# A change to a kernel

A Trainium2 kernel in raw Bass. Each change is traced through the code before it is run; then its result is given, and at the end why.

## The inputs

From the reference program:

~~~python
kernel_name = 'mk_recurrent_d1_jaxref_r8_6585af'
_drawn_inputs = setup_inputs
def setup_inputs(seed: int=0):
    np.random.seed(seed)
    _w = jnp.asarray
    def _L0_attn_setup():
        import jax, jax.numpy as jnp
        import numpy as np
        B, N, D_MODEL, H, D_HEAD = (1, 256, 128, 16, 64)
        A0, A1, LIM = (1.0, 1.0, 1.0)
        def _fastmax_causal_p1(q, k, v):
            qn = jnp.max(jnp.linalg.norm(q, axis=-1), axis=-1)[..., None, None]
            kn = jnp.max(jnp.linalg.norm(k, axis=-1), axis=-1)[..., None, None]
            q = LIM * q / qn
            k = LIM * k / kn
            n = q.shape[2]
            kv = jnp.cumsum(k[..., :, None] * v[..., None, :], axis=2)
            num = A0 * jnp.cumsum(v, axis=2) + A1 * jnp.einsum('bhnd,bhnde->bhne', q, kv)
            ksum = jnp.cumsum(k, axis=2)
            den = A0 * jnp.arange(1, n + 1, dtype=q.dtype) + A1 * jnp.einsum('bhnd,bhnd->bhn', q, ksum)
            return num / den[..., None]
        key = jax.random.key(seed)
        ks = jax.random.split(key, 6)
        s = 1.0 / np.sqrt(D_MODEL).astype(np.float32)
        return {'X': jax.random.normal(ks[0], (B, N, D_MODEL), jnp.float32), 'Wq': jax.random.normal(ks[1], (H * D_HEAD, D_MODEL), jnp.float32) * s, 'Wk': jax.random.normal(ks[2], (H * D_HEAD, D_MODEL), jnp.float32) * s, 'Wv': jax.random.normal(ks[3], (H * D_HEAD, D_MODEL), jnp.float32) * s, 'Wo': jax.random.normal(ks[4], (D_MODEL, H * D_HEAD), jnp.float32) * s, 'bo': jnp.zeros((D_MODEL,), jnp.float32)}
    _L0_attn_in = _L0_attn_setup()
    def _L0_ffn_setup():
        import jax, jax.numpy as jnp
        import numpy as np
        DIM = 128
        HIDDEN = 384
        SCALE = 1.0 / 127.0
        def _dequant(w_int, dtype):
            return w_int.astype(dtype) * jnp.asarray(SCALE, dtype)
        key = jax.random.key(seed)
        k_x, k_g, k_u, k_d = jax.random.split(key, 4)
        x = jax.random.normal(k_x, (4, 256, DIM), dtype=jnp.float32)
        w_gate = jax.random.randint(k_g, (HIDDEN, DIM), -127, 128, dtype=jnp.int32)
        w_up = jax.random.randint(k_u, (HIDDEN, DIM), -127, 128, dtype=jnp.int32)
        w_down = jax.random.randint(k_d, (DIM, HIDDEN), -127, 128, dtype=jnp.int32)
        return {'x': x, 'w_gate': w_gate, 'w_up': w_up, 'w_down': w_down}
    _L0_ffn_in = _L0_ffn_setup()
    _d = {'L0_attn_X': _L0_attn_in['X'], 'L0_attn_Wq': _L0_attn_in['Wq'], 'L0_attn_Wk': _L0_attn_in['Wk'], 'L0_attn_Wv': _L0_attn_in['Wv'], 'L0_attn_Wo': _L0_attn_in['Wo'], 'L0_attn_bo': _L0_attn_in['bo'], 'L0_ffn_w_gate': _L0_ffn_in['w_gate'], 'L0_ffn_w_up': _L0_ffn_in['w_up'], 'L0_ffn_w_down': _L0_ffn_in['w_down']}
    _x0 = _d['L0_attn_X']
    _d['L0_attn_X'] = jax.random.normal(jax.random.fold_in(jax.random.key(seed), 1), (16, 512, 128), dtype=_x0.dtype)
    del _x0
    return _d
def setup_inputs(seed=0):
    import zlib
    import numpy as np
    out = dict(_drawn_inputs(seed))
    spreads = {'L0_attn_bo': (0.0, 0.1)}
    factors = {}
    for name, (base, spread) in spreads.items():
        noise = np.random.default_rng([zlib.crc32(name.encode()), seed]).standard_normal(out[name].shape)
        drawn = base * np.exp(spread * noise) if base else spread * noise
        out[name] = jnp.asarray(drawn.astype(out[name].dtype))
    for name, factor in factors.items():
        out[name] = (out[name] * factor).astype(out[name].dtype)
    return out
~~~

## The kernel

This version passes the check below. Parts that the changes do not touch are left out, as marked.

~~~python
from contextlib import ExitStack
import concourse.bass as bass
from concourse import mybir
ALU = mybir.AluOpType
ACT = mybir.ActivationFunctionType
AX = mybir.AxisListType
F32 = mybir.dt.float32
F32R = mybir.dt.float32r
F16 = mybir.dt.float16
I32 = mybir.dt.int32
P = 128
DH = 64
VE = DH + 1
LN_EPS = 1e-5
DEQUANT = 1.0 / 127.0
X_SCALE = 64.0
V_LOG = 9
V_SCALE = 2.0 ** V_LOG
W_SCALE = 256.0
def build(nc, X, WqT, WkT, WvT, WoT, bo, WgT, WuT, WdT, out):
    NB, N, D = X.shape
    HD = WqT.shape[1]
    FF = WgT.shape[1]
    C = N // P
    NP = HD // P
    NF = FF // P
    assert D == P and N == C * P and C == 4 and NP == 8 and NF == 3
    x_dram = X.rearrange("b (c p) d -> b p c d", p=P)
    out_dram = out.rearrange("b (c p) d -> b p c d", p=P)
    with ExitStack() as ctx:
        def sb(name, shape, dt=F32):
            return ctx.enter_context(nc.sbuf_tensor(name, shape, dt))
        def pb(name):
            return ctx.enter_context(nc.psum_tensor(name, [P, 512], F32))
        def sem(name):
            return ctx.enter_context(nc.semaphore(name))
# ... lines 37 to 86 left out
        xn = sb("xn", [P, C, D])
        xr_hi = sb("xr_hi", [P, N], F32R)
        xr_lo = sb("xr_lo", [P, N], F32R)
        xh_hi = sb("xh_hi", [P, N], F16)
        xh_lo = sb("xh_lo", [P, N], F16)
# ... lines 92 to 126 left out
        b_oT = pb("b_oT")
        b_x = pb("b_x")
        b_y = pb("b_y")
        def o_bank(i):
            return b_s[i][:, 0:4 * VE].rearrange("p (c h e) -> p c h e", c=2, h=2)
# ... lines 132 to 136 left out
        ffn_in = sem("ffn_in")
        wo_in = sem("wo_in")
        x_loaded = sem("x_loaded")
        out_stored = sem("out_stored")
        scale_step = sem("scale_step")
        row_sq_ps = sem("row_sq_ps")
        wv_sq_ready = sem("wv_sq_ready")
        ones_r_ready = sem("ones_r_ready")
        diag_ready = sem("diag_ready")
        down_ps = sem("down_ps")
        wv_scaled = sem("wv_scaled")
        ffn_scaled = sem("ffn_scaled")
        wo_scaled = sem("wo_scaled")
        wq_hi_ready = sem("wq_hi_ready")
        wq_lo_ready = sem("wq_lo_ready")
        wk_hi_ready = sem("wk_hi_ready")
        wk_lo_ready = sem("wk_lo_ready")
        wv_hi_ready = sem("wv_hi_ready")
        wv_lo_ready = sem("wv_lo_ready")
        ffn_hi_ready = sem("ffn_hi_ready")
        ffn_lo_ready = sem("ffn_lo_ready")
        wo_hi_ready = sem("wo_hi_ready")
        wo_lo_ready = sem("wo_lo_ready")
        v_pad_ready = sem("v_pad_ready")
        fill_ready = sem("fill_ready")
        pool_const = sem("pool_const")
        zero_fill = sem("zero_fill")
        stats_done = sem("stats_done")
        moment_step = sem("moment_step")
        mean_ready = sem("mean_ready")
        var_ready = sem("var_ready")
        rstd_ready = sem("rstd_ready")
        xn_ready = sem("xn_ready")
        xnT_ps = sem("xnT_ps")
        xr_hi_ready = sem("xr_hi_ready")
        xh_hi_ready = sem("xh_hi_ready")
        x_lo_ready = sem("x_lo_ready")
        x_res_ready = sem("x_res_ready")
        q_ps = sem("q_ps")
        q_ready = sem("q_ready")
        q_sq_ready = sem("q_sq_ready")
        k_ps = sem("k_ps")
        k_ready = sem("k_ready")
        k_sq_ready = sem("k_sq_ready")
        v_ps = sem("v_ps")
        v_hi_ready = sem("v_hi_ready")
        v_lo_ready = sem("v_lo_ready")
        v1_ready = sem("v1_ready")
        v_sum_a = sem("v_sum_a")
        v_sum_ready = sem("v_sum_ready")
        sum_hi_ready = sem("sum_hi_ready")
        sum_lo_ready = sem("sum_lo_ready")
        norms_ps = sem("norms_ps")
        norm_max_ready = sem("norm_max_ready")
        norm_cols_ready = sem("norm_cols_ready")
        nb_ready = sem("nb_ready")
        norm_sq_ready = sem("norm_sq_ready")
        norm_inv_ready = sem("norm_inv_ready")
        q_norm_ready = sem("q_norm_ready")
        k_tok_ps = sem("k_tok_ps")
        k_tok_ready = sem("k_tok_ready")
        state_ps = sem("state_ps")
        state_part = sem("state_part")
        scores_ps = sem("scores_ps")
        weights_ready = sem("weights_ready")
        w16_hi0_ready = sem("w16_hi0_ready")
        w16_hi1_ready = sem("w16_hi1_ready")
        w16_lo0_ready = sem("w16_lo0_ready")
        w16_lo1_ready = sem("w16_lo1_ready")
        o_ps = sem("o_ps")
        rden_ready = sem("rden_ready")
        o_ready = sem("o_ready")
        oT_ps = sem("oT_ps")
# ... lines 210 to 224 left out
        def some(count):
            return not isinstance(count, int) or count > 0
        def batches(eng, body):
            body(0, True, False)
            with eng.Fori(1, NB - 1) as b:
                body(b, False, False)
            body(NB - 1, False, True)
        block = ctx.enter_context(nc.Block())
        @block.sync
        def _(sp):
            def load_x(b):
                sp.dma_start(x_in[:, :, :], x_dram[b]).then_inc(x_loaded, 16)
            def store(b):
                sp.wait_ge(out_ready, b + 1)
                sp.dma_start(out_dram[b], out_sb[:, :, :]).then_inc(out_stored, 16)
# ... lines 240 to 247 left out
            sp.dma_start(bo_col[:, :], bo.rearrange("(p o) -> p o", o=1)).then_inc(wo_in, 16)
            def body(b, first, last):
                if not first:
                    store(b - 1)
                if not last:
                    sp.wait_ge(x_res_ready, b + 1)
                    sp.wait_ge(xn_ready, b + 1)
                    load_x(b + 1)
# ... lines 256 to 259 left out
        def _(pool):
# ... lines 261 to 283 left out
            def ln_rstd_of(b):
                pool.wait_ge(var_ready, b + 1)
                pool.tensor_tensor(ln_rstd[:, :], ln_var[:, :], minus_half[:, :], ALU.pow).then_inc(rstd_ready, 1)
            def value_sums(n):
                pool.wait_ge(v1_ready, n + 1)
                if some(n):
                    pool.wait_ge(sum_hi_ready, n)
                    pool.wait_ge(sum_lo_ready, n)
                pool.tensor_tensor(v_sum[:, 0], v1[:, 0], v1[:, 1], ALU.add).then_inc(v_sum_a, 1)
                pool.wait_ge(v_sum_a, n + 1)
                pool.tensor_tensor(v_sum[:, 1], v_sum[:, 0], v1[:, 2], ALU.add).then_inc(v_sum_ready, 1)
            def value_sums_lo(n):
                pool.wait_ge(sum_hi_ready, n + 1)
                if some(n):
                    pool.wait_ge(o_ps, 2 * n)
                pool.tensor_tensor(sum_lo[:, :, :, :], v_sum[:, :, :, :], sum_hi[:, :, :, :], ALU.subtract)\
                    .then_inc(sum_lo_ready, 1)
            def weights_lo0(u):
                pool.wait_ge(w16_hi0_ready, u + 1)
                if some(2 * u):
                    pool.wait_ge(o_ps, 2 * u)
                pool.tensor_tensor(w_lo[:, 0], weights[:, 0], w_hi[:, 0], ALU.subtract).then_inc(w16_lo0_ready, 1)
            def invert_norms(n):
                pool.wait_ge(norm_sq_ready, n + 1)
                if some(n):
                    pool.wait_ge(q_norm_ready, n)
                pool.tensor_tensor(norm_inv[:, :], norm_sq[:, :], minus_half[:, 0:2], ALU.pow)\
                    .then_inc(norm_inv_ready, 1)
            def values_lo(n, par):
                pool.wait_ge(v_hi_ready, n + 1)
                pool.wait_ge(v1_ready, n + 1)
                if some(2 * n - 2):
                    pool.wait_ge(o_ps, 2 * n - 2)
                pool.tensor_tensor(v_lo[:, par, :, :, 0:DH].rearrange("p c h e -> p (c h) e"),
                                   v1[:, :, :, 0:DH].rearrange("p c h e -> p (c h) e"),
                                   v_hi[:, par, :, :, 0:DH].rearrange("p c h e -> p (c h) e"),
                                   ALU.subtract).then_inc(v_lo_ready, 1)
            pool.wait_ge(pool_const, 16)
            pool.wait_ge(fill_ready, 2)
# ... lines 323 to 328 left out
            for i, (lo, w, hi) in enumerate((
                    (wg_p[1][:, :], wg[:, :], wg_p[0][:, :]), (wu_p[1][:, :], wu[:, :], wu_p[0][:, :]),
                    (wd_p[1][:, :, :], wd[:, :, :], wd_p[0][:, :, :]))):
                pool.wait_ge(ffn_hi_ready, i + 1)
                pool.tensor_tensor(lo, w, hi.bitcast(F32), ALU.subtract).then_inc(ffn_lo_ready, 1)
            pool.wait_ge(pool_const, 18)
            pool.wait_ge(v_pad_ready, 3)
# ... lines 336 to 338 left out
            value_sums_lo(0)
            def body(b, first, last):
                for t in range(NP):
                    u = b * NP + t
                    weights_lo0(u)
                    if t == 5 and not last:
                        ln_rstd_of(b + 1)
                    if not (last and t == NP - 1):
                        value_sums(u + 1)
                        invert_norms(u + 1)
                        values_lo(u + 1, (t + 1) % 2)
                        value_sums_lo(u + 1)
            batches(pool, body)
        @block.tensor
        def _(pe):
            def split_product(out_ps, stationary, moving, start=True, stop=True):
                (s_hi, s_lo), (m_hi, m_lo) = stationary, moving
                pe.matmul(out_ps, s_hi, m_hi, start=start, stop=False, skip_group_check=True)
                pe.matmul(out_ps, s_hi, m_lo, start=False, stop=False, skip_group_check=True)
                return pe.matmul(out_ps, s_lo, m_hi, start=False, stop=stop, skip_group_check=True)
            def tile(parts, t):
                return [w[:, t * P:(t + 1) * P] for w in parts]
            xr = (xr_hi[:, :], xr_lo[:, :])
            def qk_weights(half):
                pe.wait_ge(wq_hi_ready, half)
                pe.wait_ge(wq_lo_ready, half)
                pe.wait_ge(wk_hi_ready, half)
                pe.wait_ge(wk_lo_ready, half)
            def v_weights(half):
                pe.wait_ge(wv_hi_ready, half)
                pe.wait_ge(wv_lo_ready, half)
            def ffn_weights(count):
                pe.wait_ge(ffn_hi_ready, count)
                pe.wait_ge(ffn_lo_ready, count)
            def project_qk(n, t):
                if some(n):
                    pe.wait_ge(norm_sq_ready, n)
                    pe.wait_ge(q_ready, n)
                split_product(b_q[:, :], tile(wq_p, t), xr).then_inc(q_ps, 1)
                if some(n):
                    pe.wait_ge(k_tok_ready, n)
                split_product(b_k[:, :], tile(wk_p, t), xr).then_inc(k_ps, 1)
            def project_v(n, t):
                if some(6 * n):
                    pe.wait_ge(state_part, 6 * n)
                for c in range(C):
                    mm = split_product(b_v[:, c * P:(c + 1) * P], tile((xh_hi, xh_lo), c), tile(wv_p, t))
                mm.then_inc(v_ps, 1)
            def norms(n):
                pe.wait_ge(q_ready, n + 1)
                pe.wait_ge(q_sq_ready, n + 1)
                for g in range(2):
                    pe.matmul(b_q[32 * g:32 * g + 32, 0:N // 2], head_sum[:, :],
                              q_sq[:, g * (N // 2):(g + 1) * (N // 2)], start=True, stop=True)
                pe.wait_ge(k_sq_ready, n + 1)
                for g in range(2, 4):
                    mm = pe.matmul(b_q[32 * g:32 * g + 32, 0:N // 2], head_sum[:, :],
                                   k_sq[:, (g - 2) * (N // 2):(g - 1) * (N // 2)], start=True, stop=True)
                mm.then_inc(norms_ps, 1)
            def keys_by_token(n):
                pe.wait_ge(k_ready, n + 1)
                pe.wait_ge(k_sq_ready, n + 1)
                for c in range(3):
                    mm = pe.transpose(b_k[:, c * P:(c + 1) * P], kT[:, c * P:(c + 1) * P], ident[:, :])
                mm.then_inc(k_tok_ps, 1)
            def states(n):
                pe.wait_ge(k_tok_ready, n + 1)
                pe.wait_ge(v1_ready, n + 1)
                for c in range(3):
                    for h in range(2):
                        mm = pe.matmul(st_ps[h * DH:(h + 1) * DH, c], k_tok[:, c, h * DH:(h + 1) * DH],
                                       v1[:, c, h, :], start=True, stop=True)
                mm.then_inc(state_ps, 1)
            def spread_norms(n):
                pe.wait_ge(norm_cols_ready, n + 1)
                pe.matmul(nb_ps, head_rows[:, :], norm_cols[:, :], start=True, stop=True).then_inc(nb_ready, 1)
            def scores(u):
                pe.wait_ge(q_norm_ready, u + 1)
                pe.wait_ge(k_ready, u + 1)
                if some(2 * u):
                    pe.wait_ge(o_ready, 2 * u)
                for h in range(2):
                    for c in range(C):
                        rows = slice(h * DH, (h + 1) * DH)
                        mm = pe.matmul(b_s[h][:, c * P:(c + 1) * P], kT[rows, c * P:(c + 1) * P],
                                       q_norm[rows, c * P:(c + 1) * P], start=True, stop=True)
                    mm.then_inc(scores_ps, 1)
            def attend_sums(u, par):
                pe.wait_ge(weights_ready, 2 * u + 2)
                pe.wait_ge(v_hi_ready, u + 1)
                pe.wait_ge(v_lo_ready, u + 1)
                pe.wait_ge(sum_lo_ready, u + 1)
                pe.matmul(o_bank(0)[:, 1], w_ones[:, :], v_hi[:, par, 0], start=True, stop=False,
                          skip_group_check=True)
                pe.matmul(o_bank(0)[:, 1], w_ones[:, :], v_lo[:, par, 0], start=False, stop=False,
                          skip_group_check=True)
                pe.matmul(o_bank(1), w_ones[:, :], sum_hi[:, :, :, :], start=True, stop=False,
# ... lines 436 to 438 left out
            def attend_states(u):
                pe.wait_ge(state_part, 6 * (u + 1))
                for c in range(1, C):
                    pe.matmul(o_bank(c // 2)[:, c % 2], q_norm[:, c * P:(c + 1) * P], state[:, c - 1],
                              start=False, stop=False, skip_group_check=True)
            def attend_own(u, par):
                pe.wait_ge(w16_lo0_ready, u + 1)
                pe.wait_ge(w16_lo1_ready, u + 1)
                for i in range(2):
                    for c in range(2 * i, 2 * i + 2):
                        for h in range(2):
                            mm = split_product(o_bank(i)[:, c % 2, h], (w_hi[:, h, c], w_lo[:, h, c]),
                                               (v_hi[:, par, c, h, :], v_lo[:, par, c, h, :]), start=False)
                    mm.then_inc(o_ps, 1)
            def turn_outputs(u):
                pe.wait_ge(o_ready, 2 * (u + 1))
                if some(u):
                    pe.wait_ge(oT_lo_ready, u)
                for c in range(C):
                    mm = pe.transpose(b_oT[:, c * P:(c + 1) * P], o[:, c].rearrange("p h e -> p (h e)"), ident[:, :])
                mm.then_inc(oT_ps, 1)
            def project_out(u, t, mixed_before):
                pe.wait_ge(oT_hi_ready, u + 1)
                pe.wait_ge(oT_lo_ready, u + 1)
                if t == 0:
                    if some(mixed_before):
                        pe.wait_ge(mixed_ready, mixed_before)
                split_product(b_y[:, :], [w[:, t, :] for w in wo_p], (oT_hi[:, :], oT_lo[:, :]),
                              start=(t == 0), stop=(t == NP - 1)).then_inc(y_part, 1)
            def ffn_gate(b, f):
                if f == 0:
                    if some(b):
                        pe.wait_ge(gate_ready, b)
                else:
                    pe.wait_ge(hidden_ready, b * NF + f)
                split_product(b_x[:, :], tile(wg_p, f), xr).then_inc(gate_h_ps, 1)
            def ffn_up(b, f):
                pe.wait_ge(silu_h_ready, b * NF + f + 1)
                if f == 0 and some(b):
                    pe.wait_ge(out_ready, b)
                split_product(b_x[:, :], tile(wu_p, f), xr).then_inc(up_ps, 1)
            def ffn_down(b, last):
                if not last:
                    pe.wait_ge(xh_hi_ready, b + 2)
                    pe.wait_ge(x_lo_ready, 2 * b + 4)
                for f in range(NF):
                    pe.wait_ge(hid_hi_ready, b * NF + f + 1)
                    pe.wait_ge(hid_lo_ready, b * NF + f + 1)
                    mm = split_product(b_x[:, :], [w[:, f, :] for w in wd_p], (hid_hi[:, f, :], hid_lo[:, f, :]),
                                       start=(f == 0), stop=(f == NF - 1))
                mm.then_inc(ffn_ps, 1)
            def turn_xn(b):
                pe.wait_ge(xn_ready, b + 1)
                if some(b * NF):
                    pe.wait_ge(hidden_ready, b * NF)
                for c in range(C):
                    mm = pe.transpose(b_x[:, c * P:(c + 1) * P], xn[:, c, :], ident[:, :])
                mm.then_inc(xnT_ps, 1)
            def turn_mixed(b, silu_count):
                pe.wait_ge(mixed_ready, b + 1)
                pe.wait_ge(silu_h_ready, silu_count)
                for c in range(C):
                    mm = pe.transpose(b_x[:, c * P:(c + 1) * P], mixed[:, c * P:(c + 1) * P], ident[:, :])
                mm.then_inc(final_ps, 1)
            pe.wait_ge(pool_const, 16)
            pe.wait_ge(fill_ready, 2)
            pe.wait_ge(wv_sq_ready, 1)
            for t in range(NP):
                mm = pe.matmul(b_y[:, t:t + 1], wv_sq[:, t * P:(t + 1) * P], ones[:, 0:1], start=True, stop=True)
            mm.then_inc(row_sq_ps, 1)
            turn_xn(0)
            pe.wait_ge(ones_r_ready, 1)
            for i in range(2):
                pe.wait_ge(diag_ready, i + 1)
                pe.matmul(b_s[i][:, :], ones_r[:, :], down_diag[:, 4 * i:4 * i + 4, :], start=True, stop=True)\
                    .then_inc(down_ps, 1)
            pe.wait_ge(xh_hi_ready, 1)
            pe.wait_ge(x_lo_ready, 2)
            qk_weights(1)
            project_qk(0, 0)
            v_weights(1)
            project_v(0, 0)
            pe.wait_ge(pool_const, 18)
            norms(0)
            keys_by_token(0)
            spread_norms(0)
            states(0)
            def body(b, first, last):
                for t in range(NP):
                    u = b * NP + t
                    par = t % 2
                    nt = (t + 1) % NP
                    more = not (last and t == NP - 1)
                    scores(u)
                    if more:
                        if t == NP - 1:
                            pe.wait_ge(xh_hi_ready, b + 2)
                            pe.wait_ge(x_lo_ready, 2 * b + 4)
                        if first and t == 3:
                            qk_weights(2)
                        project_qk(u + 1, nt)
                        if first and t == 3:
                            v_weights(2)
                        project_v(u + 1, nt)
                    if not (first and t == 0):
                        turn_outputs(u - 1)
                    if t == 1 and not first:
                        turn_mixed(b - 1, b * NF + 1)
                    attend_sums(u, par)
                    if more:
                        norms(u + 1)
                    attend_states(u)
                    if more:
                        keys_by_token(u + 1)
                        spread_norms(u + 1)
                    attend_own(u, par)
                    if t == 6 and not last:
                        turn_xn(b + 1)
                    if first and t == 1:
                        pe.wait_ge(wo_hi_ready, 1)
                        pe.wait_ge(wo_lo_ready, 1)
                    if not (first and t == 0):
                        project_out(u - 1, (t - 1) % NP, b)
                    if more:
                        states(u + 1)
                    if first and t in (0, 1, 7):
                        ffn_weights(min(t, 2) + 1)
                    if t in (0, 2, 4):
                        ffn_gate(b, t // 2)
                    if t in (1, 3, 5):
                        ffn_up(b, t // 2)
                    if t == 7:
                        ffn_down(b, last)
            batches(pe, body)
            turn_outputs(NB * NP - 1)
            project_out(NB * NP - 1, NP - 1, NB - 1)
            pe.wait_ge(gate_ready, NB)
            turn_mixed(NB - 1, NB * NF)
        @block.scalar
        def _(act):
            def split_hi(out, value, ready, scale=1.0):
                act.activation(out, value, ACT.Copy, scale=scale).then_inc(ready, 1)
            def copy_qk(n):
                act.wait_ge(q_ps, n + 1)
                if some(n):
                    act.wait_ge(scores_ps, 2 * n)
                act.activation(qT[:, :], b_q[:, :], ACT.Copy).then_inc(q_ready, 1)
                act.wait_ge(k_ps, n + 1)
                if some(n):
                    act.wait_ge(norms_ps, n)
                act.activation(kT[:, :], b_k[:, :], ACT.Copy).then_inc(k_ready, 1)
                act.activation(q_sq[:, :], b_q[:, :], ACT.Square).then_inc(q_sq_ready, 1)
            def copy_v(n, par):
                act.wait_ge(v_ps, n + 1)
                act.activation(v_hi[:, par, :, :, 0:DH].rearrange("p c h e -> p (c h) e"),
                               b_v[:, :].rearrange("p (c e) -> p c e", e=DH), ACT.Copy, scale=1.0 / X_SCALE)\
                    .then_inc(v_hi_ready, 1)
                if some(n):
                    act.wait_ge(state_ps, n)
                    act.wait_ge(v_sum_ready, n)
                    act.wait_ge(v_lo_ready, n)
                act.activation(v1[:, :, :, 0:DH].rearrange("p c h e -> p (c h) e"),
                               b_v[:, :].rearrange("p (c e) -> p c e", e=DH), ACT.Copy, scale=1.0 / X_SCALE)\
                    .then_inc(v1_ready, 1)
            def copy_k_tok(n):
                act.wait_ge(k_tok_ps, n + 1)
                act.activation(k_tok[:, :, :].rearrange("p c f -> p (c f)"), b_k[:, 0:3 * P], ACT.Copy)\
                    .then_inc(k_tok_ready, 1)
            def value_sums_hi(n):
                act.wait_ge(v_sum_ready, n + 1)
                if some(2 * n):
                    act.wait_ge(o_ps, 2 * n)
                act.activation(sum_hi[:, :, :, :], v_sum[:, :, :, :], ACT.Copy).then_inc(sum_hi_ready, 1)
            def weights_hi0(u):
                if some(2 * u):
                    act.wait_ge(o_ps, 2 * u)
                act.wait_ge(weights_ready, 2 * u + 1)
                act.activation(w_hi[:, 0], weights[:, 0], ACT.Copy).then_inc(w16_hi0_ready, 1)
            def copy_oT(u):
                act.wait_ge(oT_ps, u + 1)
                if some(u):
                    act.wait_ge(y_part, u)
                act.activation(oT_hi[:, :], b_oT[:, :], ACT.Copy).then_inc(oT_hi_ready, 1)
            def copy_xnT(b):
                act.wait_ge(xnT_ps, b + 1)
                if some(b * NP):
                    act.wait_ge(v_ps, b * NP)
                if some(b * NF):
                    act.wait_ge(up_ps, b * NF)
                act.activation(xr_hi[:, :], b_x[:, :], ACT.Copy).then_inc(xr_hi_ready, 1)
                act.activation(xh_hi[:, :], b_x[:, :], ACT.Copy, scale=X_SCALE).then_inc(xh_hi_ready, 1)
            def silu_hidden(b, f):
                act.wait_ge(gate_h_ps, b * NF + f + 1)
                if some(b * NF + f):
                    act.wait_ge(hidden_ready, b * NF + f)
                act.activation(silu_gate[:, :], b_x[:, :], ACT.Silu).then_inc(silu_h_ready, 1)
            def hidden_hi(b, f):
                act.wait_ge(hidden_ready, b * NF + f + 1)
                if some(b):
                    act.wait_ge(ffn_ps, b)
                act.activation(hid_hi[:, f, :], hidden[:, :], ACT.Copy).then_inc(hid_hi_ready, 1)
            act.wait_ge(wv_in, 16)
            act.activation(wv_sq[:, :], wv[:, :], ACT.Square).then_inc(wv_sq_ready, 1)
            act.wait_ge(wq_in, 16)
            act.activation(wq_p[0][:, halves[0]], wq[:, halves[0]], ACT.Copy).then_inc(wq_hi_ready, 1)
            act.wait_ge(wk_in, 16)
            act.activation(wk_p[0][:, halves[0]], wk[:, halves[0]], ACT.Copy).then_inc(wk_hi_ready, 1)
            copy_xnT(0)
            act.activation(wq_p[0][:, halves[1]], wq[:, halves[1]], ACT.Copy).then_inc(wq_hi_ready, 1)
            act.activation(wk_p[0][:, halves[1]], wk[:, halves[1]], ACT.Copy).then_inc(wk_hi_ready, 1)
            for i in range(2):
                act.wait_ge(wv_scaled, i + 1)
                act.activation(wv_p[0][:, halves[i]], wv_s[:, halves[i]], ACT.Copy).then_inc(wv_hi_ready, 1)
            for i, (part, w) in enumerate(((wg_p[0][:, :], wg[:, :]), (wu_p[0][:, :], wu[:, :]),
                                           (wd_p[0][:, :, :], wd[:, :, :]))):
                act.wait_ge(ffn_scaled, i + 1)
                act.activation(part, w, ACT.Copy).then_inc(ffn_hi_ready, 1)
            act.wait_ge(v_pad_ready, 3)
            copy_qk(0)
            copy_v(0, 0)
            copy_k_tok(0)
            value_sums_hi(0)
            act.wait_ge(wo_scaled, 1)
            act.activation(wo_p[0][:, :, :], wo_s[:, :, :], ACT.Copy).then_inc(wo_hi_ready, 1)
            def body(b, first, last):
                for t in range(NP):
                    u = b * NP + t
                    more = not (last and t == NP - 1)
                    weights_hi0(u)
                    if more:
                        copy_qk(u + 1)
                    if not (first and t == 0):
                        copy_oT(u - 1)
                    if more:
                        copy_v(u + 1, (t + 1) % 2)
                        copy_k_tok(u + 1)
                    if t in (2, 4, 6):
                        hidden_hi(b, t // 2 - 1)
                    if more:
                        value_sums_hi(u + 1)
                    if t == 6 and not last:
                        copy_xnT(b + 1)
                    if t in (0, 2, 4):
                        silu_hidden(b, t // 2)
                    if t == 7:
                        act.wait_ge(ffn_ps, b + 1)
                        if some(b):
                            act.wait_ge(mixed_ready, b)
                        act.activation(gate[:, :], b_x[:, :], ACT.Silu).then_inc(gate_ready, 1)
            batches(act, body)
            copy_oT(NB * NP - 1)
        @block.vector
        def _(dve):
            def ln_statistics(b):
                dve.wait_ge(x_loaded, 16 * (b + 1))
                for c in range(C):
                    dve.bn_stats(ln_stats[:, c, :], x_in[:, c, :]).then_inc(stats_done, 1)
            def ln_moments(b):
                dve.wait_ge(stats_done, (b + 1) * C)
                dve.tensor_tensor(ln_gap[:, :], ln_stats[:, :, 1], ln_stats[:, :, 4], ALU.subtract)\
                    .then_inc(moment_step, 1)
                dve.tensor_tensor(ln_sum[:, :], ln_stats[:, :, 1], ln_stats[:, :, 4], ALU.add)\
                    .then_inc(moment_step, 1)
                dve.tensor_tensor(ln_dev[:, :], ln_stats[:, :, 2], ln_stats[:, :, 5], ALU.add)\
                    .then_inc(moment_step, 1)
                dve.wait_ge(moment_step, 5 * b + 3)
                dve.scalar_tensor_tensor(out=ln_gap2[:, :], in0=ln_gap[:, :], scalar=0.25, in1=ln_gap[:, :],
                                         op0=ALU.mult, op1=ALU.mult).then_inc(moment_step, 1)
                dve.tensor_scalar(ln_dev2[:, :], ln_dev[:, :], 1.0 / D, LN_EPS, ALU.mult, ALU.add)\
                    .then_inc(moment_step, 1)
                dve.tensor_scalar(ln_mean[:, :], ln_sum[:, :], 0.5, None, ALU.mult).then_inc(mean_ready, 1)
                dve.wait_ge(moment_step, 5 * b + 5)
                dve.tensor_tensor(ln_var[:, :], ln_dev2[:, :], ln_gap2[:, :], ALU.add).then_inc(var_ready, 1)
            def ln_apply(b):
                dve.wait_ge(rstd_ready, b + 1)
                dve.wait_ge(mean_ready, b + 1)
                if some(b):
                    dve.wait_ge(xnT_ps, b)
                for c in range(C):
                    last = dve.tensor_scalar(xn[:, c, :], x_in[:, c, :], ln_mean[:, c:c + 1], ln_rstd[:, c:c + 1],
                                             ALU.subtract, ALU.mult)
                last.then_inc(xn_ready, 1)
            def split_xn(b):
                dve.wait_ge(xr_hi_ready, b + 1)
                dve.wait_ge(xh_hi_ready, b + 1)
                dve.tensor_tensor(xr_lo[:, :], b_x[:, :], xr_hi[:, :].bitcast(F32), ALU.subtract)\
                    .then_inc(x_lo_ready, 1)
                dve.scalar_tensor_tensor(out=xh_lo[:, :], in0=b_x[:, :], scalar=X_SCALE, in1=xh_hi[:, :],
                                         op0=ALU.mult, op1=ALU.subtract).then_inc(x_lo_ready, 1)
            def normalise_q(n):
                dve.wait_ge(norm_inv_ready, n + 1)
                dve.wait_ge(q_ready, n + 1)
                if some(2 * n):
                    dve.wait_ge(o_ps, 2 * n)
                dve.tensor_scalar(q_norm[:, :], qT[:, :], norm_inv[:, 0:1], norm_inv[:, 1:2], ALU.mult, ALU.mult)\
                    .then_inc(q_norm_ready, 1)
            def make_weights(u, h):
                dve.wait_ge(scores_ps, 2 * u + h + 1)
                if h == 0 and some(u):
                    dve.wait_ge(w16_lo0_ready, u)
                dve.scalar_tensor_tensor(out=weights[:, h], in0=b_s[h][:, :].rearrange("p (c q) -> p c q", c=C),
                                         scalar=W_SCALE, in1=causal_all, op0=ALU.add, op1=ALU.mult)\
                    .then_inc(weights_ready, 1)
            causal_all = causal[:, :].rearrange("p (o q) -> p o q", o=1).to_broadcast([P, C, P])
            def split_weights1(u):
                dve.wait_ge(weights_ready, 2 * u + 2)
                if some(2 * u):
                    dve.wait_ge(o_ps, 2 * u)
                dve.tensor_copy(w_hi[:, 1], weights[:, 1]).then_inc(w16_hi1_ready, 1)
                dve.wait_ge(w16_hi1_ready, u + 1)
                dve.tensor_tensor(w_lo[:, 1], weights[:, 1], w_hi[:, 1], ALU.subtract).then_inc(w16_lo1_ready, 1)
            def outputs_lo(u):
                dve.wait_ge(oT_hi_ready, u + 1)
                dve.tensor_tensor(oT_lo[:, :], b_oT[:, :], oT_hi[:, :].bitcast(F32), ALU.subtract)\
                    .then_inc(oT_lo_ready, 1)
            def hidden_lo(b, f):
                dve.wait_ge(hid_hi_ready, b * NF + f + 1)
                dve.tensor_tensor(hid_lo[:, f, :], hidden[:, :], hid_hi[:, f, :].bitcast(F32), ALU.subtract)\
                    .then_inc(hid_lo_ready, 1)
            def normalise(u):
                for i in range(2):
                    dve.wait_ge(o_ps, 2 * u + i + 1)
                    dve.reciprocal(rden[:, 2 * i:2 * i + 2], o_bank(i)[:, :, :, DH:VE]).then_inc(rden_ready, 1)
                if some(u):
                    dve.wait_ge(oT_ps, u)
                for i in range(2):
                    dve.wait_ge(rden_ready, 2 * u + i + 1)
                    dve.tensor_tensor(o[:, 2 * i:2 * i + 2], o_bank(i)[:, :, :, 0:DH],
                                      rden[:, 2 * i:2 * i + 2].to_broadcast([P, 2, 2, DH]), ALU.mult)\
                        .then_inc(o_ready, 1)
            def reduce_norms(n):
                dve.wait_ge(norms_ps, n + 1)
                dve.tensor_reduce(norm_max[:, :], b_q[:, 0:N // 2], AX.X, ALU.max).then_inc(norm_max_ready, 1)
                dve.wait_ge(norm_max_ready, n + 1)
                if some(n):
                    dve.wait_ge(nb_ready, n)
                dve.tensor_scalar(norm_cols[:, :], norm_pick[:, :], norm_max[:, :], None, ALU.mult)\
                    .then_inc(norm_cols_ready, 1)
            def sum_states(n, c):
                if c == 0:
                    dve.wait_ge(state_ps, n + 1)
                else:
                    dve.wait_ge(state_part, 6 * n + 2 * c)
                for h in range(2):
                    rows = slice(h * DH, (h + 1) * DH)
                    if c == 0:
                        ins = dve.tensor_copy(state[rows, 0, h], st_ps[rows, 0])
                    else:
                        ins = dve.tensor_tensor(state[rows, c, h], st_ps[rows, c], state[rows, c - 1, h], ALU.add)
                    ins.then_inc(state_part, 1)
            def copy_norms(n):
                dve.wait_ge(nb_ready, n + 1)
                if some(n):
                    dve.wait_ge(norm_inv_ready, n)
                dve.tensor_reduce(norm_sq[:, :], nb_ps.rearrange("p (j s) -> p j s", s=2), AX.X, ALU.max)\
                    .then_inc(norm_sq_ready, 1)
            def mix(b):
                dve.wait_ge(y_part, (b + 1) * NP)
                dve.wait_ge(gate_ready, b + 1)
                if some(b):
                    dve.wait_ge(final_ps, b)
                dve.scalar_tensor_tensor(out=mixed[:, :], in0=b_y[:, :], scalar=bo_col[:, :], in1=gate[:, :],
                                         op0=ALU.add, op1=ALU.mult).then_inc(mixed_ready, 1)
            def add_residual(b):
                dve.wait_ge(final_ps, b + 1)
                dve.wait_ge(x_res_ready, b + 1)
                if some(16 * b):
                    dve.wait_ge(out_stored, 16 * b)
                dve.tensor_tensor(out_sb[:, :, :].rearrange("p c d -> p (c d)"), b_x[:, :],
                                  x_res[:, :, :].rearrange("p c d -> p (c d)"), ALU.add).then_inc(out_ready, 1)
            def keep_x(b):
                if some(b):
                    dve.wait_ge(out_ready, b)
                dve.tensor_copy(x_res[:, :, :], x_in[:, :, :]).then_inc(x_res_ready, 1)
            def square_k(n):
                dve.wait_ge(k_ready, n + 1)
                if some(n):
                    dve.wait_ge(norms_ps, n)
                dve.tensor_tensor(k_sq[:, :], kT[:, :], kT[:, :], ALU.mult).then_inc(k_sq_ready, 1)
            def multiply_up(b, f):
                dve.wait_ge(up_ps, b * NF + f + 1)
                dve.tensor_tensor(hidden[:, :], b_x[:, :], silu_gate[:, :], ALU.mult)\
                    .then_inc(hidden_ready, 1)
            ln_statistics(0)
# ... lines 823 to 835 left out
                .then_inc(scale_step, 1)
            dve.wait_ge(scale_step, 4)
            dve.tensor_scalar(exp_down[:, :], exp_half[:, :], -1.0, 254.0 + V_LOG, ALU.mult, ALU.add)\
                .then_inc(scale_step, 1)
            dve.tensor_scalar(exp_up[:, :], exp_half[:, :], -1.0 * V_LOG, None, ALU.add).then_inc(scale_step, 1)
            dve.wait_ge(scale_step, 6)
            dve.tensor_scalar(scale_down[:, :], exp_down[:, :], 23, None, ALU.logical_shift_left)\
                .then_inc(scale_step, 1)
            dve.tensor_scalar(scale_up[:, :], exp_up[:, :], 23, None, ALU.logical_shift_left)\
                .then_inc(scale_step, 1)
            dve.wait_ge(scale_step, 8)
            dve.wait_ge(pool_const, 1)
            down_col = scale_down[:, :].bitcast(F32).rearrange("p (t o) -> p t o", o=1)
            up_col = scale_up[:, :].bitcast(F32).rearrange("p (t o) -> p t o", o=1)
            for i in range(2):
                dve.tensor_tensor(down_diag[:, 4 * i:4 * i + 4, :],
                                  ident[:, :].rearrange("p (o q) -> p o q", o=1).to_broadcast([P, 4, P]),
                                  down_col[:, 4 * i:4 * i + 4].to_broadcast([P, 4, P]), ALU.mult)\
                    .then_inc(diag_ready, 1)
            def qk_lo(i):
                cols = halves[i]
                dve.wait_ge(wq_hi_ready, i + 1)
                dve.tensor_tensor(wq_p[1][:, cols], wq[:, cols], wq_p[0][:, cols].bitcast(F32), ALU.subtract)\
                    .then_inc(wq_lo_ready, 1)
                dve.wait_ge(wk_hi_ready, i + 1)
                dve.tensor_tensor(wk_p[1][:, cols], wk[:, cols], wk_p[0][:, cols].bitcast(F32), ALU.subtract)\
                    .then_inc(wk_lo_ready, 1)
            def v_lo_part(i):
                cols = halves[i]
                dve.wait_ge(wv_hi_ready, i + 1)
                dve.tensor_tensor(wv_p[1][:, cols], wv_s[:, cols], wv_p[0][:, cols], ALU.subtract)\
                    .then_inc(wv_lo_ready, 1)
            for i in range(2):
                dve.wait_ge(down_ps, i + 1)
                dve.tensor_tensor(wv_s[:, halves[i]], wv[:, halves[i]], b_s[i][:, :], ALU.mult)\
                    .then_inc(wv_scaled, 1)
            split_xn(0)
            qk_lo(0)
            v_lo_part(0)
            dve.wait_ge(ffn_in, 48)
            for dst, src in ((wg[:, :], wg_i[:, :]), (wu[:, :], wu_i[:, :]), (wd[:, :, :], wd_i[:, :, :])):
                dve.tensor_scalar(dst, src, DEQUANT, None, ALU.mult).then_inc(ffn_scaled, 1)
            qk_lo(1)
            dve.wait_ge(pool_const, 18)
            dve.wait_ge(v_pad_ready, 3)
            square_k(0)
            reduce_norms(0)
            copy_norms(0)
            normalise_q(0)
            v_lo_part(1)
            dve.wait_ge(wo_in, 32)
            dve.tensor_tensor(wo_s[:, :, :], wo[:, :, :], up_col.to_broadcast([P, NP, D]), ALU.mult)\
                .then_inc(wo_scaled, 1)
            def body(b, first, last):
                for t in range(NP):
                    u = b * NP + t
                    more = not (last and t == NP - 1)
                    sum_states(u, 0)
                    make_weights(u, 0)
                    sum_states(u, 1)
                    if t == 7:
                        sum_states(u, 2)
                    make_weights(u, 1)
                    if t != 7:
                        sum_states(u, 2)
                    split_weights1(u)
                    if more:
                        square_k(u + 1)
                    if t in (2, 4, 6):
                        multiply_up(b, t // 2 - 1)
                    if more:
                        reduce_norms(u + 1)
                    if not (first and t == 0):
                        outputs_lo(u - 1)
                    if more:
                        copy_norms(u + 1)
                    if t == 1 and not first:
                        add_residual(b - 1)
                    if t in (3, 5):
                        hidden_lo(b, t // 2 - 1)
                    if t == 2:
                        keep_x(b)
                    normalise(u)
                    if more:
                        normalise_q(u + 1)
                    if t == 7:
                        hidden_lo(b, NF - 1)
                    if t == 3 and not last:
                        ln_statistics(b + 1)
                    if t == 4 and not last:
                        ln_moments(b + 1)
                    if t == 5 and not last:
                        ln_apply(b + 1)
                    if t == 6 and not last:
                        split_xn(b + 1)
                    if t == 0 and not first:
                        mix(b - 1)
                    if first and t == 0:
                        dve.wait_ge(wo_hi_ready, 1)
                        dve.tensor_tensor(wo_p[1][:, :, :], wo_s[:, :, :], wo_p[0][:, :, :].bitcast(F32),
                                          ALU.subtract).then_inc(wo_lo_ready, 1)
            batches(dve, body)
            outputs_lo(NB * NP - 1)
            mix(NB - 1)
            add_residual(NB - 1)
def kernel(L0_attn_X, L0_attn_Wq, L0_attn_Wk, L0_attn_Wv, L0_attn_Wo, L0_attn_bo,
           L0_ffn_w_gate, L0_ffn_w_up, L0_ffn_w_down):
    import numpy as np
    import concourse.bacc as bacc
    from concourse.bass_utils import run_bass_kernel_spmd
    arrays = {
        "X": np.ascontiguousarray(L0_attn_X),
        "WqT": np.ascontiguousarray(np.asarray(L0_attn_Wq).T),
        "WkT": np.ascontiguousarray(np.asarray(L0_attn_Wk).T),
        "WvT": np.ascontiguousarray(np.asarray(L0_attn_Wv).T),
        "WoT": np.ascontiguousarray(np.asarray(L0_attn_Wo).T),
        "bo": np.ascontiguousarray(L0_attn_bo),
        "WgT": np.ascontiguousarray(np.asarray(L0_ffn_w_gate).T),
        "WuT": np.ascontiguousarray(np.asarray(L0_ffn_w_up).T),
        "WdT": np.ascontiguousarray(np.asarray(L0_ffn_w_down).T),
    }
    nc = bacc.Bacc("TRN2", target_bir_lowering=False, num_devices=1)
    args = [nc.dram_tensor(n, v.shape, mybir.dt.from_np(v.dtype), kind="ExternalInput").ap()
            for n, v in arrays.items()]
    out = nc.dram_tensor("out", arrays["X"].shape, F32, kind="ExternalOutput").ap()
    build(nc, *args, out)
    result = run_bass_kernel_spmd(nc, [arrays], core_ids=[0])
    return result.results[0]["out"]
~~~

## The check

Each version is built for the chip and then run in the instruction-level simulator with its race detector on. The run must end, and the outputs must be finite and agree with the reference within bounds. A version can fail by a data race, a semaphore race, a deadlock, NaN or inf, wrong values, a read of memory that it has not written, or a refusal by the build. The simulator fills memory that was never written with NaN and refuses most reads of bytes that still belong to an earlier tile. The race detector takes semaphore waits and drains, with what follows from them, as order. Queue order serves between TensorE's matmuls and transposes, except in the row-tile case below; on another engine it does not order a compute instruction's write after an earlier compute instruction's read, whatever the distance. It also counts as data races, when nothing orders them, two engines on one PSUM bank and 32-partition quadrant, reads included; two matmuls from different row tiles of one tiling mode into one bank and quadrant; and two Pool instructions in which different Q7 cores both read or both write the same 16 partitions, the cores being counted from each operand's start partition. A wait on an engine's compute instruction covers its earlier compute instructions. Most reads of SBUF or PSUM bytes last written under another tensor's name are refused, padding included.

## Change 1, to the kernel above

~~~diff
--- before.py
+++ after.py
@@ -170,7 +170,8 @@
         xnT_ps = sem("xnT_ps")
         xr_hi_ready = sem("xr_hi_ready")
         xh_hi_ready = sem("xh_hi_ready")
-        x_lo_ready = sem("x_lo_ready")
+        xr_lo_ready = sem("xr_lo_ready")
+        xh_lo_ready = sem("xh_lo_ready")
         x_res_ready = sem("x_res_ready")
         q_ps = sem("q_ps")
         q_ready = sem("q_ready")
@@ -479,8 +480,8 @@
                 split_product(b_x[:, :], tile(wu_p, f), xr).then_inc(up_ps, 1)
             def ffn_down(b, last):
                 if not last:
-                    pe.wait_ge(xh_hi_ready, b + 2)
-                    pe.wait_ge(x_lo_ready, 2 * b + 4)
+                    pe.wait_ge(xr_lo_ready, b + 2)
+                    pe.wait_ge(xh_lo_ready, b + 2)
                 for f in range(NF):
                     pe.wait_ge(hid_hi_ready, b * NF + f + 1)
                     pe.wait_ge(hid_lo_ready, b * NF + f + 1)
@@ -512,10 +513,12 @@
                 pe.wait_ge(diag_ready, i + 1)
                 pe.matmul(b_s[i][:, :], ones_r[:, :], down_diag[:, 4 * i:4 * i + 4, :], start=True, stop=True)\
                     .then_inc(down_ps, 1)
-            pe.wait_ge(xh_hi_ready, 1)
-            pe.wait_ge(x_lo_ready, 2)
+            pe.wait_ge(xr_hi_ready, 1)
+            pe.wait_ge(xr_lo_ready, 1)
             qk_weights(1)
             project_qk(0, 0)
+            pe.wait_ge(xh_hi_ready, 1)
+            pe.wait_ge(xh_lo_ready, 1)
             v_weights(1)
             project_v(0, 0)
             pe.wait_ge(pool_const, 18)
@@ -532,13 +535,16 @@
                     scores(u)
                     if more:
                         if t == NP - 1:
-                            pe.wait_ge(xh_hi_ready, b + 2)
-                            pe.wait_ge(x_lo_ready, 2 * b + 4)
+                            pe.wait_ge(xr_hi_ready, b + 2)
+                            pe.wait_ge(xr_lo_ready, b + 2)
                         if first and t == 3:
                             qk_weights(2)
                         project_qk(u + 1, nt)
                         if first and t == 3:
                             v_weights(2)
+                        if t == NP - 1:
+                            pe.wait_ge(xh_hi_ready, b + 2)
+                            pe.wait_ge(xh_lo_ready, b + 2)
                         project_v(u + 1, nt)
                     if not (first and t == 0):
                         turn_outputs(u - 1)
@@ -551,9 +557,9 @@
                     if more:
                         keys_by_token(u + 1)
                         spread_norms(u + 1)
-                    attend_own(u, par)
                     if t == 6 and not last:
                         turn_xn(b + 1)
+                    attend_own(u, par)
                     if first and t == 1:
                         pe.wait_ge(wo_hi_ready, 1)
                         pe.wait_ge(wo_lo_ready, 1)
@@ -672,12 +678,12 @@
                     if more:
                         copy_v(u + 1, (t + 1) % 2)
                         copy_k_tok(u + 1)
+                    if t == 6 and not last:
+                        copy_xnT(b + 1)
                     if t in (2, 4, 6):
                         hidden_hi(b, t // 2 - 1)
                     if more:
                         value_sums_hi(u + 1)
-                    if t == 6 and not last:
-                        copy_xnT(b + 1)
                     if t in (0, 2, 4):
                         silu_hidden(b, t // 2)
                     if t == 7:
@@ -718,13 +724,15 @@
                     last = dve.tensor_scalar(xn[:, c, :], x_in[:, c, :], ln_mean[:, c:c + 1], ln_rstd[:, c:c + 1],
                                              ALU.subtract, ALU.mult)
                 last.then_inc(xn_ready, 1)
-            def split_xn(b):
+            def split_xr(b):
                 dve.wait_ge(xr_hi_ready, b + 1)
                 dve.wait_ge(xh_hi_ready, b + 1)
                 dve.tensor_tensor(xr_lo[:, :], b_x[:, :], xr_hi[:, :].bitcast(F32), ALU.subtract)\
-                    .then_inc(x_lo_ready, 1)
+                    .then_inc(xr_lo_ready, 1)
+            def split_xh(b):
+                dve.wait_ge(xh_hi_ready, b + 1)
                 dve.scalar_tensor_tensor(out=xh_lo[:, :], in0=b_x[:, :], scalar=X_SCALE, in1=xh_hi[:, :],
-                                         op0=ALU.mult, op1=ALU.subtract).then_inc(x_lo_ready, 1)
+                                         op0=ALU.mult, op1=ALU.subtract).then_inc(xh_lo_ready, 1)
             def normalise_q(n):
                 dve.wait_ge(norm_inv_ready, n + 1)
                 dve.wait_ge(q_ready, n + 1)
@@ -869,7 +877,8 @@
                 dve.wait_ge(down_ps, i + 1)
                 dve.tensor_tensor(wv_s[:, halves[i]], wv[:, halves[i]], b_s[i][:, :], ALU.mult)\
                     .then_inc(wv_scaled, 1)
-            split_xn(0)
+            split_xr(0)
+            split_xh(0)
             qk_lo(0)
             v_lo_part(0)
             dve.wait_ge(ffn_in, 48)
@@ -915,6 +924,8 @@
                         hidden_lo(b, t // 2 - 1)
                     if t == 2:
                         keep_x(b)
+                    if t == 6 and not last:
+                        split_xr(b + 1)
                     normalise(u)
                     if more:
                         normalise_q(u + 1)
@@ -927,7 +938,7 @@
                     if t == 5 and not last:
                         ln_apply(b + 1)
                     if t == 6 and not last:
-                        split_xn(b + 1)
+                        split_xh(b + 1)
                     if t == 0 and not first:
                         mix(b - 1)
                     if first and t == 0:
~~~

### Trace

1. Hunks in order.
- Semaphores: `x_lo_ready` becomes `xr_lo_ready` and `xh_lo_ready`.
- `ffn_down`: its wait on `xh_hi_ready` goes, and it waits on both new semaphores at `b + 2`. It touches bank `b_x`.
- PE prologue: `project_qk(0, 0)` follows `xr_hi_ready`, `xr_lo_ready` at 1. The xh waits move in front of `project_v(0, 0)`.
- PE body, t=7: the same split at `b + 2`.
- PE body, t=6: `turn_xn(b + 1)` moves ahead of `attend_own` (`b_x` against `b_s`).
- ACT, t=6: `copy_xnT(b + 1)` moves ahead of `hidden_hi` and `value_sums_hi`.
- DVE: `split_xn` becomes `split_xr` and `split_xh`. The prologue calls both. At t=6 `split_xr` sits before `normalise`, and `split_xh` keeps the old place.

2. Names and counts. The three printed uses of `x_lo_ready` and the two calls of `split_xn` are all replaced. Each new semaphore has one incrementing instruction per batch: 1 in the prologue, then one per non-last body, so NB in all. The highest wait is at body NB-2, where `b + 2` = NB. The count is met exactly. Increments come from DVE alone, in order, so no other increment can meet these waits. One more semaphore is added; the printed list stays well below 256.

3. Does the early `project_qk` read unwritten data? Of the x parts it reads `xr_hi` and `xr_lo` only. In the prologue ACT writes `xr_hi` (`xr_hi_ready` = 1) and DVE writes `xr_lo` (`xr_lo_ready` = 1); PE waits for both. `project_v` reads `xh_hi`, `xh_lo` after its own waits at 1. At t=7 of b=0 all four waits are at 2, raised by `copy_xnT(1)`, `split_xr(1)` and `split_xh(1)`. At b=5 they are at 7. `ffn_gate` for the next batch comes at t=0, after these waits on the same queue. Reads are covered.

4. Can the new xr overwrite the old while it is read? At b=0, `copy_xnT(1)` waits `v_ps` ≥ 8 and `up_ps` ≥ 3. `v_ps` = 8 comes from `project_v(7)`, issued by PE at t=6 after `project_qk(7)`; matmuls complete in program order, so both are done. `up_ps` = 3 is `ffn_up(0, 2)` at t=5, and the last `ffn_gate` is at t=4. No later instruction reads the old `xr` or `xh`, since `ffn_down` reads `hid` parts. DVE writes `xr_lo` after `xr_hi_ready` and `xh_lo` after `xh_hi_ready`, so both inherit ACT's waits. Same for b=5: 48 and 18. Closed by those two ACT waits.

5. Bank `b_x` around the moved `turn_xn(b + 1)`. Prior users in batch 0: `ffn_up(0, 2)` on PE, and `multiply_up(0, 2)` on DVE at t=6. `turn_xn(1)` waits `hidden_ready` ≥ 3, which is that `multiply_up`. ACT's `silu_hidden(0, 2)` had finished before `ffn_up(0, 2)` by `silu_h_ready`. Then ACT reads `b_x` twice after `xnT_ps` = 2. DVE's `split_xr` waits both `xr_hi_ready` and `xh_hi_ready`, so it does not share the bank with ACT's second read. That second wait is what prevents the collision, and it is present. `split_xh` is another DVE read on the same queue.

6. Is the dropped `xh_hi_ready` wait in `ffn_down` needed? Its first matmul overwrites `b_x` at t=7. PE has waited `xr_lo_ready` and `xh_lo_ready` ≥ b+2; the DVE instructions behind them waited for `xh_hi_ready` ≥ b+2. ACT's two reads and DVE's two reads are therefore all finished. PE also waits `xh_hi_ready` directly earlier in t=7. Closed.

7. Deadlock at t=6, u=8b+6; take b=0, u=6. PE before `turn_xn(1)`: `spread_norms(7)` needs `norm_cols_ready` 8, from DVE `reduce_norms(7)`, before `split_xr`. `keys_by_token(7)` needs `k_ready` 8 (ACT `copy_qk`, before `copy_xnT`) and `k_sq_ready` 8 (DVE, before). `attend_states(6)` needs `state_part` 42, early on DVE. `attend_sums(6)` prints a need for `sum_lo_ready` 7, made by Pool for u=6 after ACT's t=5 `value_sums_hi(6)`; part of `attend_sums` is left out, but it is not changed.
`turn_xn(1)` needs `xn_ready` 2, from DVE t=5 `ln_apply(1)`, and `hidden_ready` 3, from DVE t=6 before `reduce_norms`. Nothing here needs `normalise(6)`.

8. ACT before `copy_xnT(1)`: `copy_k_tok(7)` needs `k_tok_ps` 8, raised by PE before `turn_xn`. `copy_v(7)` needs `state_ps` 7 and `v_sum_ready`, `v_lo_ready` 7, all from t=5. `copy_oT(5)` needs `oT_ps` 6 and `y_part` 5. Does `value_sums_hi(7)` stand in the way? It waits `o_ps` ≥ 14, raised by `attend_own(6)`, which is now behind `turn_xn`; but on ACT it now follows `copy_xnT`. The old ACT order would have made DVE's early `split_xr` wait on it, and `attend_own(6)` does not wait for `normalise(6)`, so neither order closes a cycle.

9. DVE: `split_xr(1)` needs only step 8. Then `normalise(6)` needs `o_ps` 13 and 14, from `attend_own(6)`, whose inputs are `w16_lo1_ready` 7 (DVE `split_weights1`, earlier) and `w16_lo0_ready` 7 (Pool, first in t=6, after ACT's first t=6 instruction). Pool's `value_sums_lo(7)` waits on `sum_hi_ready` 8, from ACT after `attend_own(6)`; no instruction of step 7 or 8 needs it. At t=7 `ffn_down(0)` needs `hid_hi_ready` 3 (ACT, after `copy_xnT`) and `hid_lo_ready` 3 (DVE t=7 after `normalise_q`), as well as `xh_lo_ready` 2. `normalise(7)` needs `attend_own(7)`, which PE issues before `ffn_down`. No cycle.

10. Orders lost by the moves. `xnT_ps` no longer covers `attend_own(u)`. Did ACT or DVE use that? `value_sums_hi(7)`, `weights_hi0(7)`, `split_weights1(7)` and `normalise_q(7)` each wait on `o_ps` 14 themselves, and `normalise` waits before reading. `xr_hi_ready` no longer covers `hidden_hi(b, 2)` or `value_sums_hi`. `hidden` is next written by `multiply_up(b+1, 0)`, behind `up_ps`, behind `ffn_down`, which waited both `hid` semaphores. `sum_hi` is read on PE behind `sum_lo_ready`, whose Pool producer waited `sum_hi_ready`. `hid_hi[:, 2]` is rewritten after ACT's `ffn_ps` wait.

11. `xn`: `turn_xn(b + 1)` reads after `xn_ready` b+2, and the next `ln_apply` waits `xnT_ps`. Operand legality: the two DVE instructions are unchanged in form, each with one PSUM input.

12. Forecast. No fault was found. The riskiest new access is DVE's early `split_xr` read of `b_x` beside ACT's second read; `dve.wait_ge(xh_hi_ready, b + 1)` inside `split_xr` closes it. Next is the early overwrite of `xr_hi`, closed by ACT's waits on `v_ps` and `up_ps`. The arithmetic is unchanged, so the version should pass.

Verdict before the run: it passes the check (chance of passing: 94 in 100).

### Result

The version passed the check.

## Why change 1 passed

A near version failed with a data race:

~~~text
PsumBankConflict: PSUM bank conflict (core 0): DVE READ(b_x) and the earlier Activation READ(b_x) both use PSUM bank 6, partitions 0-31, and nothing orders them: the earlier instruction is Activation instruction #5 and engine DVE is only synchronized with Activation instructions through #4.
Prior Instruction I-3478 : ACT Activation out=[dt.float16@xh_hi_set:[[512, 128], [1, 512]]] in=[dt.float32@b_x_set:[[512, 128], [1, 512]], 0, 64, 0] func=ActivationFunctionType.Copy  update:S[xh_hi_ready]++1
[cut]
~~~

From that version to this one:

~~~diff
--- before.py
+++ after.py
@@ -561,6 +561,4 @@
                         turn_xn(b + 1)
                     attend_own(u, par)
-                    if more:
-                        states(u + 1)
                     if first and t == 1:
                         pe.wait_ge(wo_hi_ready, 1)
@@ -568,4 +566,6 @@
                     if not (first and t == 0):
                         project_out(u - 1, (t - 1) % NP, b)
+                    if more:
+                        states(u + 1)
                     if first and t in (0, 1, 7):
                         ffn_weights(min(t, 2) + 1)
@@ -727,4 +727,5 @@
             def split_xr(b):
                 dve.wait_ge(xr_hi_ready, b + 1)
+                dve.wait_ge(xh_hi_ready, b + 1)
                 dve.tensor_tensor(xr_lo[:, :], b_x[:, :], xr_hi[:, :].bitcast(F32), ALU.subtract)\
                     .then_inc(xr_lo_ready, 1)
~~~

`copy_xnT` reads `b_x` twice on ACT: first into `xr_hi`, raising `xr_hi_ready`, then into `xh_hi`, raising `xh_hi_ready`. `xr_lo` needs only the first result, so splitting `split_xn` into `split_xr` and `split_xh` makes the second wait look needless in `split_xr`. It is needed for the bank: without it DVE may read `b_x` while ACT makes its second read. The line that keeps it right is `dve.wait_ge(xh_hi_ready, b + 1)` in `split_xr`.

The near version lacked that line. It also issued `states(u + 1)` before `project_out` on PE; that call does not touch `b_x`, and the message does not concern it. Its message names an ACT read of `b_x` that writes `xh_hi` and updates `xh_hi_ready`, as Activation instruction #5, with DVE synchronized only through #4. Counting the ACT prologue gives `wv_sq`, the first `wq_p` and `wk_p` halves, `xr_hi`, then `xh_hi`: #5. The DVE instruction is not printed; it is likely the `xr_lo` subtraction of `split_xr(0)`.

The deciding rule is bank and quadrant exclusivity, reads against reads included. The check and the message state it, and the Trainium skill's PSUM page says that ScalarE-read with VectorE-read raises `PSUM_COLLISION` on trn2. In the passing kernel `split_xn` waited for both semaphores before its first read. The near version's behaviour on a chip is not run.

The trace in hindsight. Step 5 decided it: `split_xr` "waits both `xr_hi_ready` and `xh_hi_ready`, so it does not share the bank with ACT's second read". Step 12 ranks this access as the riskiest and names the same line. No step about order or data proved false here. Step 2 miscounts the names: `x_lo_ready` has three printed waits, and also its declaration and two increments; the diff replaces them all. Recounted: 48 and 18 for `copy_xnT(6)`, `state_part` 42, and `o_ps` 13 and 14 all stand. Step 7 touches `attend_sums`, partly left out, and says so. The pass settles, for the simulator, the doubts about a cycle at t=6 and about orders lost by moving `turn_xn` and `copy_xnT`.

To carry over. When a DVE helper that reads a PSUM bank is split so that one half can start sooner, check that it still waits for every ACT read of that bank, including an ACT read whose result the half does not use.
